# A change to a kernel

A Trainium2 kernel in raw Bass. Each change is traced through the code before it is run; then its result is given, and at the end why.

## The inputs

From the reference program:

~~~python
kernel_name = 'mk_adj_preln_d4_adj_r2_c7b0a1'
~~~

The reference program's inputs, by name, type and shape:

~~~text
x: float32 [8, 1024, 128]
adj: int32 [8, 1024, 1024]
L0_gnn_Wq: float32 [128, 128]
L0_gnn_bq: float32 [128]
L0_gnn_Wk: float32 [128, 128]
L0_gnn_bk: float32 [128]
L0_gnn_Wv: float32 [128, 128]
L0_gnn_bv: float32 [128]
L0_gnn_Wo: float32 [128, 128]
L0_gnn_bo: float32 [128]
L0_gnn_gamma: float32 [128]
L0_gnn_beta: float32 [128]
L1_gnn_weight: float32 [3, 128, 128]
L1_gnn_w_ih: float32 [384, 128]
L1_gnn_w_hh: float32 [384, 128]
L1_gnn_b_ih: float32 [384]
L1_gnn_b_hh: float32 [384]
L2_gnn_W: float32 [256, 128]
L2_gnn_b: float32 [128]
L3_gnn_w_rel1: float32 [2, 128, 128]
L3_gnn_w_root1: float32 [128, 128]
L3_gnn_b1: float32 [128]
L3_gnn_w_rel2: float32 [2, 128, 128]
L3_gnn_w_root2: float32 [128, 128]
L3_gnn_b2: float32 [128]
~~~

## The kernel

This version passes the check below. Parts that the changes do not touch are left out, as marked.

~~~python
import concourse.bass as bass
from concourse import mybir
from contextlib import ExitStack
P = 128
BATCH, NODES, DIM = 8, 1024, 128
TILES = NODES // P
HEADS = 4
HEAD = DIM // HEADS
HALF = 512
HALVES = NODES // HALF
PER_HALF = HALF // P
LAYERS = 3
CONVS = 2
GATES = 3
# ... lines 15 to 21 stand in the diff
RINGS = {"a": 4, "b": 3}
STREAM_A = (
    [(("a_stats", 0), 3), (("a_norm", 0), 5), (("a_q",), 3), (("a_k",), 3), (("a_v",), 2)],
    [(("a_step", s), 2.7) for s in range(STEPS + 2)],
    [(("a_rinv",), 2), (("a_y",), 3), (("a_stats", 1), 4), (("a_ynorm",), 4), (("a_gain",), 5),
     (("a_stats", 2), 4), (("a_norm", 1), 5)]
    + [w for layer in range(LAYERS) for w in (
        [(("a_gather", layer, j), 3.5) for j in range(HALVES)]
# ... lines 30 to 38 stand in the diff
def weave(a, b):
    whole_a, whole_b = sum(w for _, w in a), sum(w for _, w in b)
    order, at_a, at_b, a, b = [], 0.0, 0.0, list(a), list(b)
    while a or b:
        if a and (not b or at_a * whole_b <= at_b * whole_a):
            stage, w = a.pop(0)
            at_a += w
        else:
            stage, w = b.pop(0)
            at_b += w
        order.append(stage)
    return order
# ... lines 51 to 57 stand in the diff
    if name == "a_gather":
        return ["u" + rest]
    if name == "a_gates":
# ... lines 61 to 66 stand in the diff
        return [f"rank_{t}_{j}" for t in range(TILES) for j in range(HALVES)]
    if name == "b_cgather":
        return ["cu" + rest]
    if name == "b_conv":
        return ["cy" + rest]
    return []
def turn_table(order):
    table = {}
    for stream in RINGS:
        names = [n for stage in order if stage[0].startswith(stream) for n in turns_of(stage)]
        table.update((name, (stream, i)) for i, name in enumerate(names))
    return table
def program(nc, A, out):
    f32, f16, bf16 = mybir.dt.float32, mybir.dt.float16, mybir.dt.bfloat16
    i32, f8 = mybir.dt.int32, mybir.dt.float8e4
# ... lines 82 to 86 left out
    with ctx:
        def sb(name, shape, dt):
            return ctx.enter_context(nc.sbuf_tensor(name, shape, dt))
        def sem(name):
            s = ctx.enter_context(nc.semaphore(name))
            sems.append(s)
            return s
        sems = []
        ident = sb("ident", [P, P], f32)
        ident16 = sb("ident16", [P, P], f16)
        upto = sb("upto", [P, P], f16)
        ones16 = sb("ones16", [P, P], f16)
# ... lines 99 to 112 left out
        ones_row = sb("ones_row", [P, NODES], f16)
        slotnum = sb("slotnum", [P, SLOTS + 1], f32)
        raw = sb("raw", [P, 2, NODES], i32)
        edge = sb("edge", [P, TILES, NODES], f16)
        barred = edge[:, :, :].rearrange("p t n -> p (t n)").bitcast(bf16)\
            .rearrange("p (t n) -> p t n", t=TILES)
        edge1 = sb("edge1", [P, TILES, NODES], u8)
        ahead1 = sb("ahead1", [P, TILES, NODES], u8)
# ... lines 121 to 123 left out
        ahT = sb("ahT", [P, NODES], f32)
        h = sb("h", [P, TILES, DIM], f32)
        hT = sb("hT", [P, NODES], f32)
        high = sb("high", [P, TILES, DIM], f16)
        low = sb("low", [P, TILES, DIM], f16)
        ahigh = sb("ahigh", [P, TILES, DIM], f16)
        alow = sb("alow", [P, TILES, DIM], f16)
        stats = [sb(f"stats_{w}", [P, TILES, 6], f32) for w in "ab"]
        meanvar = [sb(f"meanvar_{w}", [P, TILES, 2], f32) for w in "ab"]
        rstd = [sb(f"rstd_{w}", [P, TILES], f32) for w in "ab"]
        shift = [sb(f"shift_{w}", [P, TILES], f32) for w in "ab"]
        ignored = sb("ignored", [P, NODES], f16)
        stack = sb("stack", [P, 2, HEADS, NODES], f16)
        qs, ks = stack[:, 0, :, :], stack[:, 1, :, :]
# ... lines 138 to 146 stand in the diff
        rinv = sb("rinv", [P, STEPS], f32)
        rwide = sb("rwide", [P, TILES, HEADS, HEAD], f32)
        qk32 = [attU, rwide[:, :, :, :].rearrange("p a b c -> p (a b c)")]
        uT = sb("uT", [P, NODES], f32)
        auT = attU
        gates = stack[:, :, :, :].rearrange("p a b c -> p (a b c)").bitcast(f32)\
            .rearrange("p (g n) -> p g n", g=8)
        R, X, Z, N = range(4)
        elu = sb("elu", [P, 4, HALF], f32)
        edgeT = sb("edgeT", [P, TILES, NODES], f16)
        onehot = sb("onehot", [P, 2, NODES], f16)
        maxrank = sb("maxrank", [P, TILES, HALVES], f32)
        slots_f = sb("slots_f", [P, TILES], f32)
        slots_all = sb("slots_all", [P, TILES], f32)
        first_f = sb("first_f", [1, TILES], f32)
        extra_i = sb("extra_i", [1, TILES], i32)
        first_i = sb("first_i", [1, TILES], i32)
        outdeg = sb("outdeg", [P, TILES], f32)
        maxdeg = sb("maxdeg", [P, 1], f32)
# ... lines 166 to 171 stand in the diff
        PT = AB[:, 2:4, :]
        O = ctx.enter_context(nc.psum_tensor("O", [P, HALF], f32))
        G = ctx.enter_context(nc.psum_tensor("G", [P, RINGS["b"], HALF], f32))
        const_loaded = sem("const_loaded")
        ident_set = sem("ident_set")
        wgate_made = sem("wgate_made")
        x_loaded = sem("x_loaded")
        raw_loaded = [sem(f"raw_loaded{i}") for i in range(2)]
        edge_ready, edge1_ready, barred_ready = sem("edge_ready"), sem("edge1_ready"), sem("barred_ready")
        outdeg_ready = sem("outdeg_ready")
        maxdeg_ready = sem("maxdeg_ready")
        filled = {w: [sem(f"filled_{w}{i}") for i in range(n)] for w, n in RINGS.items()}
        drained = {w: [sem(f"drained_{w}{i}") for i in range(n)] for w, n in RINGS.items()}
        stats_ready = [sem(f"stats_ready_{w}") for w in "ab"]
        meanvar_ready = [sem(f"meanvar_ready_{w}") for w in "ab"]
        var_ready = [sem(f"var_ready_{w}") for w in "ab"]
        rstd_ready = [sem(f"rstd_ready_{w}") for w in "ab"]
        shift_ready = [sem(f"shift_ready_{w}") for w in "ab"]
        ah_ready = sem("ah_ready")
        ynorm_ready, gain_step, ax_ready = sem("ynorm_ready"), sem("gain_step"), sem("ax_ready")
        ahead1_ready = sem("ahead1_ready")
        h_ready = sem("h_ready")
        high_ready, low_ready = sem("high_ready"), sem("low_ready")
        ahigh_ready, alow_ready = sem("ahigh_ready"), sem("alow_ready")
# ... lines 196 to 202 stand in the diff
        summed, sum_kept = sem("summed"), sem("sum_kept")
        rwide_ready = sem("rwide_ready")
        att_ready = sem("att_ready")
        act_gate = sem("act_gate")
        dve_gate = sem("dve_gate")
        edgeT_ready, rank_ready, slots_summed, slots_known, table_ready = (
            sem("edgeT_ready"), sem("rank_ready"), sem("slots_summed"), sem("slots_known"), sem("table_ready"))
        limit_step, limited = sem("limit_step"), sem("limited")
        onehot_ready = sem("onehot_ready")
# ... lines 212 to 217 stand in the diff
        dve_small = sem("dve_small")
        with nc.Block() as block:
            LOADS = [(wq, A["wqT"]), (wk, A["wkT"]), (wv, A["wvT"]), (wo, A["woT"]), (wih, A["wihT"]),
                     (whh, A["whhT"]), (wmsgT, A["wmsgT"]), (wpool, A["wpool"]), (wroot, A["wroot"]),
                     (wrel, A["wrel"]), (cols, A["cols"]), (rows, A["rows"])]
            @block.sync
            def _(sp):
                for dst, src in LOADS:
                    sp.dma_start(dst[tuple([slice(None)] * len(dst.shape))], src).then_inc(const_loaded, 16)
            @block.gpsimd
            def _(pool):
# ... lines 229 to 231 left out
                nc.gpsimd.memset(ones16[:, :], 1.0)
# ... lines 233 to 237 left out
                for m in (ident, ident16):
                    nc.gpsimd.affine_select(out=m[:, :], in_=m[:, :], compare_op=ALU.not_equal, fill=1.0,
                                            base=0, pattern=[[-1, P]], channel_multiplier=1).then_inc(ident_set, 1)
                nc.gpsimd.affine_select(out=upto[:, :], in_=upto[:, :], compare_op=ALU.is_gt, fill=1.0,
# ... lines 242 to 249 left out
            def _(dve):
                dve.wait_ge(const_loaded, 16 * len(LOADS))
                nc.vector.tensor_scalar(cols[:, BQ:BQ + 1], cols[:, BQ:BQ + 1], HEAD ** -0.5, None, op0=ALU.mult)
# ... lines 253 to 261 left out
        def stages(block, ahead, graph):
            ORDER = [stage for part in range(len(STREAM_A)) for stage in weave(
                STREAM_A[part] if ahead is not None else [], STREAM_B[part] if graph is not None else [])]
            TURN = turn_table(ORDER)
            BANKS = {"a": AB, "b": G}
            def halves(j):
                return slice(j * HALF, (j + 1) * HALF), slice(j * PER_HALF, (j + 1) * PER_HALF)
# ... lines 269 to 274 left out
            def wait_filled(eng, name):
                bank, before, full, _ = place_of(name)
                eng.wait_ge(full, before + 1)
                return bank
            def wait_drained(eng, *names):
                for name in names:
                    _, before, _, empty = place_of(name)
                    eng.wait_ge(empty, before + 1)
            def is_drained(ins, name):
                ins.then_inc(place_of(name)[3], 1)
# ... lines 285 to 287 left out
            @block.sync
            def _(sp):
                if graph is not None:
                    sp.dma_start(edge1[:, :, :], ahead1[:, :, :]).then_inc(edge1_ready, 16)
                if ahead is not None:
                    sp.dma_start(ax[:, :, :], A["x"][bass.ds(ahead, 1), :, :]
                                 .rearrange("o (t p) c -> p (o t) c", p=P)).then_inc(x_loaded, 16)
                    def load_tile(t):
                        if t >= 2:
                            sp.wait_ge(ahead1_ready, t - 1)
                            sp.wait_ge(barred_ready, t - 1)
                        sp.dma_start(raw[:, t % 2, :], A["adj"][bass.ds(ahead, 1), t * P:(t + 1) * P, :]
# ... lines 300 to 311 stand in the diff
                    wait_drained(sp, *(f"cnat{CONVS - 1}_{j}" for j in range(HALVES)))
                    sp.dma_start(out[bass.ds(graph, 1), :, :].rearrange("o (t p) c -> p (o t) c", p=P),
                                 h[:, :, :]).then_inc(stored, 16)
                    sp.wait_ge(stored, 16)
            @block.gpsimd
            def _(pool):
                def rstd_of(w, n):
                    pool.wait_ge(meanvar_ready[w], TILES * (n + 1))
                    nc.gpsimd.tensor_scalar(rstd[w][:, :], meanvar[w][:, :, 1], EPS, None,
                                            op0=ALU.add).then_inc(var_ready[w], 1)
                    pool.wait_ge(var_ready[w], n + 1)
                    nc.gpsimd.tensor_tensor(rstd[w][:, :], rstd[w][:, :], minus_half[:, :],
# ... lines 324 to 333 left out
                for stage in ORDER:
                    if stage[0] == "b_stats":
# ... lines 336 to 344 left out
                    elif stage == ("b_rank",):
# ... lines 346 to 349 left out
            def _(act):
                def affine(w, n, dst, src, func, done):
                    act.wait_ge(shift_ready[w], n + 1)
                    for t in range(TILES):
                        nc.scalar.activation(dst[:, t, :], src[:, t, :], func, scale=rstd[w][:, t:t + 1],
                                             bias=shift[w][:, t:t + 1]).then_inc(done, 1)
                def to_T(name, dst):
                    for j in range(HALVES):
                        bank = wait_filled(act, f"{name}_{j}")
                        is_drained(nc.scalar.activation(dst[:, halves(j)[0]], bank, ACT.Copy), f"{name}_{j}")
                def a_norm(n):
# ... lines 361 to 364 left out
                    to_T(f"ahT{n}", ahT)
                def a_part(i):
                    for j in range(HALVES):
                        act.wait_ge(qk32_ready, HALVES * i + j + 1)
                        nc.scalar.activation(parts[i][0][:, halves(j)[0]], qk32[i][:, halves(j)[0]],
                                             ACT.Copy).then_inc(part_high, 1)
                def a_step(s):
                    if s < STEPS:
                        act.wait_ge(masked_ready, s + 1)
                        if s >= 2:
                            act.wait_ge(turned[1], s - 1)
                        nc.scalar.activation(prob[:, s % 2, :], masked[:, s % 2, :], ACT.Exp, scale=-1.0,
                                             bias=negmax[:, s:s + 1], accum_out=rowsum[:, s:s + 1])\
                            .then_inc(probs_ready, 1)
# ... lines 379 to 384 stand in the diff
                                                 in_tiles(PT[:, j, :]), ACT.Copy).then_inc(probT_ready[j], 1)
                def a_outdeg(t):
                    act.wait_ge(edge_ready, t + 1)
                    if t:
                        act.wait_ge(outdeg_ready, t)
                    nc.scalar.activation(ignored[:, :], edge[:, t, :], ACT.Copy,
                                         accum_out=outdeg[:, t:t + 1]).then_inc(outdeg_ready, 1)
                def b_norm(n):
                    affine(1, n, h, x, ACT.Relu, h_ready)
                    act.wait_ge(h_ready, TILES * (n + 1))
                    nc.scalar.activation(high[:, :, :], h[:, :, :], ACT.Copy).then_inc(high_ready, 1)
                    to_T(f"hT{n}", hT)
                def a_gather(layer, j):
                    bank = wait_filled(act, f"u{layer}_{j}")
                    is_drained(nc.scalar.activation(auT[:, halves(j)[0]], bank, ACT.Copy), f"u{layer}_{j}")
                def a_gates(layer, j):
                    g = 4 * j
                    for name, place, func, b_ in (("r", R, ACT.Tanh, 0), ("hn", X, ACT.Identity, 2),
                                                  ("z", Z, ACT.Tanh, 1)):
                        bank = wait_filled(act, f"{name}{layer}_{j}")
                        is_drained(nc.scalar.activation(gates[:, g + place, :], bank, func, scale=0.5,
                                                        bias=half_b[:, b_:b_ + 1]), f"{name}{layer}_{j}")
                    wait_drained(act, f"in{layer}_{j}")
                    nc.scalar.activation(gates[:, g + N, :], gates[:, g + X, :], ACT.Tanh,
                                         bias=cols[:, BIH + 2:BIH + 3]).then_inc(act_gate, 1)
                def outdeg_tiles(layer, j):
                    k, n = layer * HALVES + j, LAYERS * HALVES
                    return range(TILES * k // n, TILES * (k + 1) // n)
                def high_of(dst, name, done):
                    for j in range(HALVES):
                        nc.scalar.activation(dst[:, halves(j)[1], :], in_tiles(wait_filled(act, f"{name}_{j}")),
                                             ACT.Copy).then_inc(done, 1)
                def a_edgeT():
                    if graph is not None:
                        act.wait_ge(pool_done, 1)
# ... lines 420 to 425 stand in the diff
                for stage in ORDER:
                    name, args = stage[0], stage[1:]
                    if name == "a_norm":
                        a_norm(*args)
                    elif name in ("a_q", "a_k"):
                        a_part("qk".index(name[2]))
                    elif name == "a_step":
                        a_step(*args)
                    elif name == "a_ynorm":
                        affine(0, 1, ah, ah, ACT.Identity, ynorm_ready)
                    elif name == "a_gather":
                        a_gather(*args)
                        for t in outdeg_tiles(*args):
                            a_outdeg(t)
                    elif name == "a_gates":
                        a_gates(*args)
                    elif name == "a_natural" and args[0] < LAYERS - 1:
                        high_of(ahigh, f"nat{args[0]}", ahigh_ready)
                    elif name == "a_edgeT":
# ... lines 445 to 450 stand in the diff
                        high_of(high, f"cnat{args[0]}", high_ready)
            @block.tensor
            def _(pe):
                def fill(name):
                    bank, before, _, empty = place_of(name)
                    if before:
                        pe.wait_ge(empty, before)
                    return bank
                def is_full(ins, name):
                    ins.then_inc(place_of(name)[2], 1)
                def turn_half(name, j, src):
                    bank = fill(name)
                    for t in range(PER_HALF):
                        last = nc.tensor.transpose(bank[:, t * P:(t + 1) * P], src(j * PER_HALF + t), ident[:, :])
                    is_full(last, name)
                def in_T(src):
                    return lambda t: src[:, t * P:(t + 1) * P]
                def gather(name, j, parts, mask):
                    bank = fill(name)
                    for t in range(TILES):
                        for k, part in enumerate(parts):
                            last = nc.tensor.matmul(bank, part[:, t, :], mask[:, t, halves(j)[0]],
                                                    start=(t == 0 and k == 0),
                                                    stop=(t == TILES - 1 and k == 1))
                    is_full(last, name)
                def a_norm(n):
                    for j in range(HALVES):
                        pe.wait_ge(ah_ready, TILES * n + PER_HALF * (j + 1))
                        turn_half(f"ahT{n}_{j}", j, lambda t: ah[:, t, :])
                def a_part(name, w):
                    for j in range(HALVES):
                        wait_drained(pe, f"ahT0_{j}")
                        bank = fill(f"{name}_{j}")
                        is_full(nc.tensor.matmul(bank, w[:, :], ahT[:, halves(j)[0]], start=True, stop=True),
                                f"{name}_{j}")
                def a_v():
                    for j in range(HALVES):
                        bank = fill(f"v_{j}")
                        for t in range(PER_HALF):
                            last = nc.tensor.matmul(bank[:, t * P:(t + 1) * P], in_T(ahT)(j * PER_HALF + t), wv[:, :],
                                                    start=True, stop=True)
# ... lines 492 to 499 stand in the diff
                        pe.wait_ge(masked_ready, s)
                    for j in range(HALVES):
                        last = nc.tensor.matmul(S[:, halves(j)[0]], qs[:, hd, t * P:(t + 1) * P],
                                                ks[:, hd, halves(j)[0]], start=True, stop=True)
                    last.then_inc(scores_ready, 1)
                def turn_probs(s):
                    pe.wait_ge(probs_ready, s + 1)
                    for j in range(2):
                        if s:
                            pe.wait_ge(probT_ready[j], s)
                        else:
                            pe.wait_ge(drained["a"][2 + j], used_before(("a_step", 0), "a", 2 + j))
                        for t in range(PER_HALF):
                            m = j * PER_HALF + t
                            last = nc.tensor.transpose(PT[:, j, t * P:(t + 1) * P],
                                                       prob[:, s % 2, m * P:(m + 1) * P], ident[:, :])
                        last.then_inc(turned[j], 1)
                def weigh(t):
# ... lines 518 to 521 left out
                    for j in range(2):
                        pe.wait_ge(probT_ready[j], HEADS * (t + 1))
                    for m in range(TILES):
                        for hd in range(HEADS):
                            last = nc.tensor.matmul(O[HEAD * hd:HEAD * (hd + 1), 0:P],
                                                    v[:, m, HEAD * hd:HEAD * (hd + 1)],
                                                    probT[:, (t * HEADS + hd) % RING, m, :],
                                                    start=(m == 0), stop=(m == TILES - 1))
                    last.then_inc(summed, 1)
                def a_step(s):
# ... lines 532 to 535 left out
                    if s > HEADS and s % HEADS == 1:
                        weigh(s // HEADS - 1)
                def a_rinv():
# ... lines 539 to 542 left out
                    for j in range(HALVES):
                        turn_half(f"rinvT_{j}", j, lambda t: rwide[:, t, :, :].rearrange("p a b -> p (a b)"))
                def a_y():
                    for j in range(HALVES):
                        pe.wait_ge(att_ready, j + 1)
                        bank = fill(f"y_{j}")
                        for t in range(PER_HALF):
                            last = nc.tensor.matmul(bank[:, t * P:(t + 1) * P], in_T(attU)(j * PER_HALF + t), wo[:, :],
                                                    start=True, stop=True)
                        is_full(last, f"y_{j}")
                def b_norm(n):
                    for j in range(HALVES):
                        pe.wait_ge(h_ready, TILES * n + PER_HALF * (j + 1))
                        turn_half(f"hT{n}_{j}", j, lambda t: h[:, t, :])
                def a_gather(layer, j):
# ... lines 558 to 560 left out
                    else:
                        wait_drained(pe, f"nat{layer - 1}_0", f"nat{layer - 1}_1")
                    gather(f"u{layer}_{j}", j, (ahigh, alow), edge)
                def a_gates(layer, j):
                    half = halves(j)[0]
# ... lines 566 to 568 left out
                    def gate(name, g, *sides):
                        bank = fill(f"{name}{layer}_{j}")
                        for k, (w, src) in enumerate(sides):
                            last = nc.tensor.matmul(bank, w[:, g * DIM:(g + 1) * DIM], src[:, half],
                                                    start=(k == 0), stop=(k == len(sides) - 1))
                        is_full(last, f"{name}{layer}_{j}")
# ... lines 575 to 579 left out
                def a_natural(layer):
                    for j in range(HALVES):
                        pe.wait_ge(dve_gate, (layer * HALVES + j + 1) * 4)
                        turn_half(f"nat{layer}_{j}", j, in_T(ahT))
                def a_edgeT():
                    pe.wait_ge(limited, 1)
                    for t in range(TILES):
                        bank = fill(f"edgeT_{t}").bitcast(f16)
                        for n in range(TILES):
                            last = nc.tensor.transpose(bank[:, n * P:(n + 1) * P], edge[:, n, t * P:(t + 1) * P],
                                                       ident16[:, :])
                        is_full(last, f"edgeT_{t}")
                def b_rank():
                    for t in range(TILES):
                        for j in range(HALVES):
                            bank = fill(f"rank_{t}_{j}")
                            is_full(nc.tensor.matmul(bank, upto[:, :], edgeT[:, t, halves(j)[0]],
# ... lines 597 to 600 left out
                def b_slot(i):
# ... lines 602 to 604 left out
                    for j in range(HALVES):
                        name = f"slot{i}_{j}"
                        is_full(pick(fill(name), i // FIXED, halves(j)[0], onehot[:, i % 2, :]), name)
                def b_extra():
                    for bank in range(HALVES):
                        pe.wait_ge(drained["b"][bank], used_before(("b_extra",), "b", bank))
                    pe.wait_ge(table_ready, 2)
                    for t in range(TILES):
                        extra = pe.value_load(extra_i[0:1, t:t + 1], min_val=0, max_val=SLOTS - FIXED)
                        first = pe.value_load(first_i[0:1, t:t + 1], min_val=0, max_val=(SLOTS - FIXED) * TILES)
                        with pe.If(extra > 0):
                            with pe.Fori(0, extra) as k:
                                pe.wait_ge(extra_ready, first + (k + 1))
                                for j in range(HALVES):
                                    pick(G[:, j, :], t, halves(j)[0], onehot[:, 0, :]).then_inc(picked[j], 1)
                    for j in range(HALVES):
                        pe.wait_ge(pooled[j], first + (extra + 1))
                def b_pool():
                    pe.wait_ge(pool_done, 1)
                    wait_drained(pe, "hT0_0", "hT0_1")
                    for j in range(HALVES):
                        bank = fill(f"pool_{j}")
                        for t in range(PER_HALF):
                            o, n = bank[:, t * P:(t + 1) * P], j * PER_HALF + t
                            nc.tensor.matmul(o, in_T(hT)(n), wpool[:, 0, :], start=True, stop=False)
                            last = nc.tensor.matmul(o, in_T(uT)(n), wpool[:, 1, :], start=False, stop=True)
# ... lines 631 to 642 stand in the diff
                    else:
                        wait_drained(pe, f"cnat{c - 1}_0", f"cnat{c - 1}_1")
                    gather(f"cu{c}_{j}", j, (high, low), edge1[:, :, :].bitcast(f8))
                def b_conv(c, j):
                    if c == 0:
                        wait_drained(pe, f"hT1_{j}")
                    wait_drained(pe, f"cu{c}_{j}")
                    bank, half = fill(f"cy{c}_{j}"), halves(j)[0]
                    nc.tensor.matmul(bank, wroot[:, c, :], hT[:, half], start=True, stop=False)
                    is_full(nc.tensor.matmul(bank, wrel[:, c, :], uT[:, half], start=False, stop=True), f"cy{c}_{j}")
                def b_cnatural(c):
                    for j in range(HALVES):
                        pe.wait_ge(elu_dve, (c * HALVES + j) * 2 + 2)
                        turn_half(f"cnat{c}_{j}", j, in_T(hT))
                for stage in ORDER:
# ... lines 658 to 676 left out
                    elif name == "a_natural":
                        a_natural(*args)
                    elif name == "a_edgeT":
                        a_edgeT()
                    elif name == "b_norm":
                        b_norm(*args)
                    elif name == "b_rank":
                        b_rank()
                    elif name == "b_slot":
                        b_slot(*args)
                    elif name == "b_extra":
                        b_extra()
                    elif name == "b_pool":
# ... lines 690 to 695 stand in the diff
                        b_conv(*args)
                    elif name == "b_cnatural":
                        b_cnatural(*args)
            @block.vector
            def _(dve):
                small = [0]
                def link(ins):
                    small[0] += 1
                    ins.then_inc(dve_small, 1)
                    dve.wait_ge(dve_small, small[0])
                def mean_and_var(w, n, src):
# ... lines 707 to 715 left out
                def add_row(name, dst, row):
                    for j in range(HALVES):
                        bank = wait_filled(dve, f"{name}_{j}")
                        is_drained(nc.vector.tensor_tensor(
                            dst[:, halves(j)[1], :], in_tiles(bank),
                            rows[:, row:row + 1, :].to_broadcast([P, PER_HALF, DIM]), op=ALU.add), f"{name}_{j}")
# ... lines 722 to 727 left out
                def a_part(i):
                    for j in range(HALVES):
                        half, name = halves(j)[0], f"{'qk'[i]}_{j}"
                        nc.vector.tensor_scalar(qk32[i][:, half], wait_filled(dve, name), (HEAD ** -0.5, 1.0)[i],
# ... lines 732 to 734 left out
                        is_drained(nc.vector.tensor_tensor(parts[i][1][:, half], qk32[i][:, half], parts[i][0][:, half],
                                                           op=ALU.subtract), name)
                def a_step(s):
                    if s < STEPS:
                        dve.wait_ge(scores_ready, s + 1)
                        dve.wait_ge(barred_ready, s // HEADS + 1)
                        if s >= 2:
                            dve.wait_ge(probs_ready, s - 1)
                        nc.vector.tensor_tensor_reduce(out=masked[:, s % 2, :], in0=S[:, :],
                                                       in1=barred[:, s // HEADS, :], scale=-1.0, scalar=3.0e38,
                                                       op0=ALU.add, op1=ALU.min,
                                                       accum_out=negmax[:, s:s + 1]).then_inc(masked_ready, 1)
                    if s > HEADS and s % HEADS == 2:
                        keep_sum(s // HEADS - 1)
                    if s >= HEADS and s % HEADS == 0:
                        t = s // HEADS - 1
# ... lines 751 to 755 left out
                def a_rinv():
                    keep_sum(TILES - 1)
                    dve.wait_ge(probs_ready, STEPS)
                    link(nc.vector.reciprocal(rinv[:, :], rowsum[:, :]))
                    nc.vector.tensor_copy(rwide[:, :, :, :].rearrange("p a b c -> p (a b) c"),
                                          rinv[:, :].unsqueeze(2).to_broadcast([P, STEPS, HEAD])).then_inc(rwide_ready, 1)
                    dve.wait_ge(sum_kept, TILES)
                    for j in range(HALVES):
                        half, name = halves(j)[0], f"rinvT_{j}"
# ... lines 765 to 768 left out
                def a_gain():
                    dve.wait_ge(ynorm_ready, TILES)
                    for src, row, op in ((ah, GAMMA, ALU.mult), (ah, BETA, ALU.add)):
                        link(nc.vector.tensor_tensor(ah[:, :, :], src[:, :, :],
                                                     rows[:, row:row + 1, :].to_broadcast([P, TILES, DIM]), op=op))
                    link(nc.vector.tensor_tensor(ax[:, :, :], ax[:, :, :], ah[:, :, :], op=ALU.add))
# ... lines 775 to 782 left out
                def b_norm(n):
# ... lines 784 to 787 left out
                def a_gates(layer, j):
                    g, half, step = 4 * j, halves(j)[0], (layer * HALVES + j) * 4
# ... lines 790 to 793 left out
                    is_drained(nc.vector.tensor_tensor(gates[:, g + X, :], gates[:, g + X, :],
# ... lines 795 to 805 left out
                def low_of(dst, highs, name, high_is, high_count):
                    for j in range(HALVES):
                        bank, tiles = in_tiles(wait_filled(dve, f"{name}_{j}")), halves(j)[1]
                        dve.wait_ge(high_is, high_count + j)
                        is_drained(nc.vector.tensor_tensor(dst[:, tiles, :], bank, highs[:, tiles, :],
                                                           op=ALU.subtract), f"{name}_{j}")
                def add_to(dst, src, name):
                    for j in range(HALVES):
                        bank, tiles = in_tiles(wait_filled(dve, f"{name}_{j}")), halves(j)[1]
                        is_drained(nc.vector.tensor_tensor(dst[:, tiles, :], src[:, tiles, :], bank, op=ALU.add),
                                   f"{name}_{j}")
                    wait_drained(dve, f"{name}_0", f"{name}_1")
                def a_limit():
                    last = f"u{LAYERS - 1}"
                    wait_filled(dve, f"{last}_0")
                    wait_filled(dve, f"{last}_1")
# ... lines 822 to 824 left out
                    link(nc.vector.tensor_copy(maxdeg_i[:, :], maxdeg_all[0:1, :]))
                    most = dve.value_load(maxdeg_i[0:1, 0:1], min_val=0, max_val=NODES)
# ... lines 827 to 835 left out
                def b_rank():
                    for t in range(TILES):
                        for j in range(HALVES):
                            here = edgeT[:, t, halves(j)[0]]
                            is_drained(nc.vector.tensor_tensor_reduce(
# ... lines 841 to 845 left out
                def b_table():
                    dve.wait_ge(slots_known, 1)
                    link(nc.vector.tensor_scalar(slots_all[0:1, :], slots_all[0:1, :], -float(FIXED), 0.0,
                                                 op0=ALU.add, op1=ALU.max))
                    link(nc.vector.tensor_tensor_scan(first_f[:, :], ones_row[0:1, 0:TILES], slots_all[0:1, :], 0.0,
# ... lines 851 to 854 left out
                    link(nc.vector.memset(uT[:, :], 0.0))
                    set_onehot(0)
                def set_onehot(i):
                    nc.vector.tensor_scalar(onehot[:, i % 2, :], edgeT[:, i // FIXED, :],
                                            slotnum[:, i % FIXED:i % FIXED + 1], None,
                                            op0=ALU.is_equal).then_inc(onehot_ready, 1)
                def b_slot(i):
                    if i + 1 < TILES * FIXED:
# ... lines 863 to 865 left out
                    for j in range(HALVES):
                        half, name = halves(j)[0], f"slot{i}_{j}"
                        if i:
                            wait_drained(dve, f"slot{i - 1}_{j}")
                        is_drained(nc.vector.tensor_tensor(uT[:, half], uT[:, half], wait_filled(dve, name),
                                                           op=ALU.max), name)
                def b_extra():
                    wait_drained(dve, *(f"slot{TILES * FIXED - 1}_{j}" for j in range(HALVES)))
# ... lines 874 to 876 left out
                    for t in range(TILES):
                        extra = dve.value_load(extra_i[0:1, t:t + 1], min_val=0, max_val=SLOTS - FIXED)
                        first = dve.value_load(first_i[0:1, t:t + 1], min_val=0, max_val=(SLOTS - FIXED) * TILES)
                        with dve.If(extra > 0):
                            with dve.Fori(0, extra) as k:
                                for j in range(HALVES):
                                    dve.wait_ge(pooled[j], first + (k + 1))
                                nc.vector.tensor_scalar(onehot[:, 0, :], edgeT[:, t, :],
                                                        slotnum[:, bass.ds(k + FIXED, 1)], None,
                                                        op0=ALU.is_equal).then_inc(extra_ready, 1)
                                for j in range(HALVES):
                                    half = halves(j)[0]
                                    dve.wait_ge(picked[j], first + (k + 1))
                                    nc.vector.tensor_tensor(uT[:, half], uT[:, half], G[:, j, :],
                                                            op=ALU.max).then_inc(pooled[j], 1)
                    for j in range(HALVES):
                        dve.wait_ge(pooled[j], first + (extra + 1))
                    dve.sem_inc(pool_done, 1)
                def b_pool():
                    add_row("pool", h, BPOOL)
                    wait_drained(dve, "pool_0", "pool_1")
# ... lines 898 to 911 stand in the diff
                    bank = wait_filled(dve, name)
                    nc.vector.tensor_scalar(elu[:, 2 * j, :], bank, bias, 0.0, op0=ALU.add,
                                            op1=ALU.min).then_inc(elu_dve, 1)
                    is_drained(nc.vector.tensor_scalar(elu[:, 2 * j + 1, :], bank, bias, 0.0, op0=ALU.add,
                                                       op1=ALU.max), name)
                    wait_drained(dve, name)
                    dve.wait_ge(elu_act, c * HALVES + j + 1)
                    nc.vector.scalar_tensor_tensor(hT[:, half], elu[:, 2 * j, :], -1.0, elu[:, 2 * j + 1, :],
                                                   op0=ALU.add, op1=ALU.add).then_inc(elu_dve, 1)
                for stage in ORDER:
                    name, args = stage[0], stage[1:]
                    if name == "a_stats":
# ... lines 924 to 926 left out
                    elif name in ("a_q", "a_k"):
                        a_part("qk".index(name[2]))
# ... lines 929 to 942 left out
                    elif name == "a_natural":
                        if args[0] < LAYERS - 1:
                            low_of(alow, ahigh, f"nat{args[0]}", ahigh_ready, 2 + HALVES * args[0])
                        else:
                            add_to(ax, ax, f"nat{args[0]}")
                    elif name == "a_limit":
                        a_limit()
                    elif name == "b_stats":
                        mean_and_var(1, args[0], x)
                    elif name == "b_norm":
                        b_norm(*args)
                    elif name == "b_rank":
                        b_rank()
                    elif name == "b_table":
                        b_table()
                    elif name == "b_slot":
                        b_slot(*args)
                    elif name == "b_extra":
                        b_extra()
                    elif name == "b_pool":
                        b_pool()
                    elif name == "b_degree":
                        b_degree()
# ... lines 966 to 984 left out
def kernel(**inputs):
# ... lines 986 to 991 left out
    layout = {
# ... lines 993 to 997 left out
        "wroot": np.stack([a["L3_gnn_w_root1"], a["L3_gnn_w_root2"]], 1),
        "wrel": np.stack([a["L3_gnn_w_rel1"][1], a["L3_gnn_w_rel2"][1]], 1),
        "cols": np.concatenate([column_blocks(a[n]) for n in (
            "L0_gnn_bq", "L0_gnn_bk", "L1_gnn_b_ih", "L1_gnn_b_hh", "L3_gnn_b1", "L3_gnn_b2")], 1),
        "rows": np.broadcast_to(np.stack([a[n] for n in (
# ... lines 1003 to 1010 left out
    out = nc.dram_tensor("out_0_dram", (BATCH, NODES, DIM), mybir.dt.float32, kind="ExternalOutput").ap()
# ... lines 1012 to 1014 left out
~~~

## The check

Each version is built for the chip and then run in the instruction-level simulator with its race detector on. The run must end, and the outputs must be finite and agree with the reference within bounds. A version can fail by a data race, a semaphore race, a deadlock, NaN or inf, wrong values, a read of memory that it has not written, or a refusal by the build. The simulator fills memory that was never written with NaN and refuses most reads of bytes that still belong to an earlier tile.

## Change 1, to the kernel above

~~~diff
--- before.py
+++ after.py
@@ -15,7 +15,7 @@
 STEPS = TILES * HEADS
 RING = 5
 SLOTS = 25
-FIXED = 5
+FIXED = 6
 BIG = 2.0 ** 100
 EPS = 1e-5
 F8_ONE = 0x38
@@ -30,9 +30,10 @@
         + [(("a_gates", layer, j), 6) for j in range(HALVES)] + [(("a_natural", layer), 3)])]
     + [(("a_limit",), 1), (("a_edgeT",), 4)])
 STREAM_B = (
-    [(("b_stats", 0), 3), (("b_rank",), 9), (("b_norm", 0), 5), (("b_table",), 2)],
+    [(("b_stats", 0), 3), (("b_rank",), 9), (("b_norm", 0), 5), (("b_table",), 2),
+     (("b_degree",), 5)],
     [(("b_slot", i), 2.3) for i in range(TILES * FIXED)],
-    [(("b_extra",), 12), (("b_pool",), 5), (("b_stats", 1), 3), (("b_degree",), 4), (("b_norm", 1), 5)]
+    [(("b_extra",), 12), (("b_pool",), 5), (("b_stats", 1), 3), (("b_degrec",), 3), (("b_norm", 1), 5)]
     + [w for c in range(CONVS) for w in (
         [(("b_cgather", c, j), 3.5) for j in range(HALVES)] + [(("b_conv", c, j), 3) for j in range(HALVES)]
         + [(("b_cnatural", c), 3)])])
@@ -51,7 +52,7 @@
 def turns_of(stage):
     name, rest = stage[0], "_".join(map(str, stage[1:]))
     both = {"a_norm": "ahT" + rest, "a_q": "q", "a_k": "k", "a_v": "v", "a_rinv": "rinvT", "a_y": "y",
-            "b_norm": "hT" + rest, "a_natural": "nat" + rest, "b_pool": "pool", "b_degree": "deg",
+            "b_norm": "hT" + rest, "a_natural": "nat" + rest, "b_pool": "pool", "b_degrec": "degrec",
             "b_cnatural": "cnat" + rest}
     if name in both:
         return [f"{both[name]}_{j}" for j in range(HALVES)]
@@ -61,6 +62,8 @@
         return [g + rest for g in ("r", "hn", "in", "z")]
     if name == "a_edgeT":
         return [f"edgeT_{t}" for t in range(TILES)]
+    if name == "b_degree":
+        return ["degcol"]
     if name == "b_slot":
         return [f"slot{rest}_{j}" for j in range(HALVES)]
     if name == "b_rank":
@@ -138,9 +141,10 @@
         v = sb("v", [P, TILES, DIM], f32)
         masked = sb("masked", [P, 2, NODES], f32)
         prob = sb("prob", [P, 2, NODES], f32)
-        parts = [[masked[:, i, :].bitcast(f16)[:, a * NODES:(a + 1) * NODES] for a in range(2)]
-                 for i in range(2)]
         probT = sb("probT", [P, RING, TILES, P], f32)
+        all_parts = probT[:, RING - 2:RING, :, :].rearrange("p a t n -> p (a t n)").bitcast(f16)\
+            .rearrange("p (a n) -> p a n", a=4)
+        parts = [[all_parts[:, 2 * i + a, :] for a in range(2)] for i in range(2)]
         negmax = sb("negmax", [P, STEPS], f32)
         rowsum = sb("rowsum", [P, STEPS], f32)
         attU = sb("attU", [P, NODES], f32)
@@ -166,6 +170,8 @@
         maxdeg_all = sb("maxdeg_all", [P, 1], f32)
         maxdeg_i = sb("maxdeg_i", [1, 1], i32)
         count = ignored
+        deg = sb("deg", [P, TILES], f32)
+        degwide = elu[:, 0:2, :].rearrange("p a b -> p (a b)").rearrange("p (t c) -> p t c", t=TILES)
         degrec = sb("degrec", [P, NODES], f32)
         AB = ctx.enter_context(nc.psum_tensor("AB", [P, RINGS["a"], HALF], f32))
         S = AB[:, 0:2, :].rearrange("p a b -> p (a b)")
@@ -196,7 +202,7 @@
         hT_ready = sem("hT_ready")
         qk32_ready = sem("qk32_ready")
         part_high = sem("part_high")
-        stacked = sem("stacked")
+        stacked = [sem(f"stacked{hd}") for hd in range(HEADS)]
         scores_ready, masked_ready, probs_ready = sem("scores_ready"), sem("masked_ready"), sem("probs_ready")
         turned = [sem(f"turned{i}") for i in range(2)]
         probT_ready = [sem(f"probT_ready{i}") for i in range(2)]
@@ -212,6 +218,7 @@
         extra_ready = sem("extra_ready")
         pooled = [sem(f"pooled{i}") for i in range(HALVES)]
         picked = [sem(f"picked{i}") for i in range(HALVES)]
+        degwide_ready = sem("degwide_ready")
         pool_done = sem("pool_done")
         elu_dve, elu_act = sem("elu_dve"), sem("elu_act")
         stored = sem("stored")
@@ -300,12 +307,12 @@
                                      .rearrange("o p m -> p (o m)")).then_inc(raw_loaded[t % 2], 16)
                     load_tile(0)
                     load_tile(1)
-                    for i, dst in enumerate((qs, ks)):
-                        wait_drained(sp, *(f"{'qk'[i]}_{j}" for j in range(HALVES)))
-                        for rows_, part in enumerate(((0, 1, 0, 1), (0, 0, 1, 1))[i]):
-                            for hd in range(HEADS):
-                                sp.dma_start(dst[HEAD * rows_:HEAD * (rows_ + 1), hd, :],
-                                             parts[i][part][HEAD * hd:HEAD * (hd + 1), :]).then_inc(stacked, 16)
+                    wait_drained(sp, *(f"{w}_{j}" for w in "qk" for j in range(HALVES)))
+                    for hd in range(HEADS):
+                        for block_, (q_part, k_part) in enumerate(((0, 0), (1, 0), (0, 1), (1, 1))):
+                            sp.dma_start(stack[HEAD * block_:HEAD * (block_ + 1), :, hd, :],
+                                         all_parts[HEAD * hd:HEAD * (hd + 1), q_part:2 + k_part + 1:2 + k_part - q_part, :])\
+                                .then_inc(stacked[hd], 16)
                     for t in range(2, TILES):
                         load_tile(t)
                 if graph is not None:
@@ -379,6 +386,9 @@
                     if 1 <= s <= STEPS:
                         for j in range(2):
                             act.wait_ge(turned[j], s)
+                            if s == RING - 1:
+                                for hd in range(HEADS):
+                                    act.wait_ge(stacked[hd], 16 * 4)
                             if s > RING:
                                 act.wait_ge(summed, (s - 1 - RING) // HEADS + 1)
                             nc.scalar.activation(probT[:, (s - 1) % RING, j * PER_HALF:(j + 1) * PER_HALF, :],
@@ -420,6 +430,8 @@
                     for t in range(TILES):
                         bank = wait_filled(act, f"edgeT_{t}")
                         is_drained(nc.scalar.activation(edgeT[:, t, :], bank.bitcast(f16), ACT.Copy), f"edgeT_{t}")
+                def b_degrec():
+                    to_T("degrec", degrec)
                 def b_conv(c, j):
                     act.wait_ge(elu_dve, (c * HALVES + j) * 2 + 1)
                     nc.scalar.activation(elu[:, 2 * j, :], elu[:, 2 * j, :], ACT.Exp).then_inc(elu_act, 1)
@@ -445,6 +457,8 @@
                         a_edgeT()
                     elif name == "b_norm":
                         b_norm(*args)
+                    elif name == "b_degrec":
+                        b_degrec()
                     elif name == "b_conv":
                         b_conv(*args)
                     elif name == "b_cnatural" and args[0] < CONVS - 1:
@@ -492,8 +506,9 @@
                         is_full(last, f"v_{j}")
                 def scores(s):
                     t, hd = s // HEADS, s % HEADS
+                    if s < HEADS:
+                        pe.wait_ge(stacked[hd], 16 * 4)
                     if s == 0:
-                        pe.wait_ge(stacked, 16 * 2 * 4 * HEADS)
                         for bank in (0, 1):
                             pe.wait_ge(drained["a"][bank], used_before(("a_step", 0), "a", bank))
                     else:
@@ -631,12 +646,16 @@
                         is_full(last, f"pool_{j}")
                 def b_degree():
                     pe.wait_ge(edge1_ready, 16)
-                    for j in range(HALVES):
-                        bank = fill(f"deg_{j}")
-                        for t in range(TILES):
-                            last = nc.tensor.matmul(bank, ones16[:, :], edge1[:, t, halves(j)[0]].bitcast(f8),
-                                                    start=(t == 0), stop=(t == TILES - 1))
-                        is_full(last, f"deg_{j}")
+                    bank = fill("degcol")
+                    for t in range(TILES):
+                        for n in range(TILES):
+                            last = nc.tensor.matmul(bank[:, t:t + 1], edge1[:, n, t * P:(t + 1) * P].bitcast(f8),
+                                                    ones16[:, 0:1], start=(n == 0), stop=(n == TILES - 1))
+                    is_full(last, "degcol")
+                def b_degrec():
+                    pe.wait_ge(degwide_ready, 1)
+                    for j in range(HALVES):
+                        turn_half(f"degrec_{j}", j, lambda t: degwide[:, t, :])
                 def b_cgather(c, j):
                     if c == 0:
                         pe.wait_ge(low_ready, 2)
@@ -690,6 +709,8 @@
                         b_pool()
                     elif name == "b_degree":
                         b_degree()
+                    elif name == "b_degrec":
+                        b_degrec()
                     elif name == "b_cgather":
                         b_cgather(*args)
                     elif name == "b_conv":
@@ -898,14 +919,15 @@
                     link(nc.vector.scalar_tensor_tensor(x[:, :, :], h[:, :, :], 0.0, x[:, :, :],
                                                         op0=ALU.max, op1=ALU.add))
                 def b_degree():
-                    for j in range(HALVES):
-                        bank = wait_filled(dve, f"deg_{j}")
-                        is_drained(nc.vector.tensor_scalar(degrec[:, halves(j)[0]], bank, 1.0, None, op0=ALU.max),
-                                   f"deg_{j}")
-                    wait_drained(dve, "deg_0", "deg_1")
-                    link(nc.vector.reciprocal(degrec[:, :], degrec[:, :]))
+                    is_drained(nc.vector.tensor_scalar(deg[:, :], wait_filled(dve, "degcol")[:, 0:TILES], 1.0, None,
+                                                       op0=ALU.max), "degcol")
+                    wait_drained(dve, "degcol")
+                    link(nc.vector.reciprocal(deg[:, :], deg[:, :]))
+                    nc.vector.tensor_copy(degwide[:, :, :],
+                                          deg[:, :].unsqueeze(2).to_broadcast([P, TILES, P])).then_inc(degwide_ready, 1)
                 def b_cgather(c, j):
                     bank, half = wait_filled(dve, f"cu{c}_{j}"), halves(j)[0]
+                    wait_drained(dve, f"degrec_{j}")
                     is_drained(nc.vector.tensor_tensor(uT[:, half], bank, degrec[:, half], op=ALU.mult), f"cu{c}_{j}")
                 def b_conv(c, j):
                     bias, half, name = cols[:, BCONV + c:BCONV + c + 1], halves(j)[0], f"cy{c}_{j}"
~~~

### Trace

1. Hunks in order.
- `FIXED` 5 → 6: slot stages, `slotnum` columns, bounds of `extra_i` and `first_i`.
- `STREAM_B`: `b_degree` moves to the end of part 0; `b_degrec` is new in part 2.
- `turns_of`: one turn `degcol`, two turns `degrec_j`, on the three banks of `G`.
- `parts` moves from `masked` into slots 3 and 4 of `probT`, as `all_parts`.
- `deg` [P, 8] f32 is new; `degwide` aliases `elu[:, 0:2, :]`.
- `stacked` becomes four semaphores; `degwide_ready` is new.
- SP: 16 two-plane DMAs into `stack` in place of 32.
- ACT: waits on `stacked` at `s == RING - 1`; new `b_degrec`.
- PE: per-head waits in `scores`, new `b_degree` and `b_degrec`, dispatch line.
- DVE: new `b_degree`, and a wait in `b_cgather`.

2. `FIXED`. The slot stages are i = 0..47; `i // FIXED` runs 0..7 and `i % FIXED` 0..5. `edgeT` has 8 tiles and `slotnum` 26 columns. In `b_extra`, k reaches at most 18, so `k + FIXED` is at most 24, inside 26. `first` is bounded by 19 * 8 = 152, and both loads compute the bound from `FIXED`. `b_table` subtracts `float(FIXED)`. Does the one-hot parity change? The last slot, 47, uses plane 1 and 46 uses plane 0, the same parity as 39 and 38 before; the extra loop writes plane 0 after `wait_drained(dve, slot47_j)`, which comes after slot 46's matmuls on in-order PE. A node with fewer than six neighbours gets an all-zero one-hot column and 0, and `uT` starts at 0 with relu inputs, so max is unchanged. Closed.

3. Turns on `G`. `turn_table` enumerates names from `ORDER`: rank 16 turns, hT0 2, `degcol` 1, slots 96, then pool, degrec, hT1 and the convolution names. `degcol` shifts every later bank by one, but `fill`, `wait_filled` and `is_drained` all go through `place_of`, and `b_extra` asks `used_before` for banks 0 and 1. Its raw use of those banks ends at `pe.wait_ge(pooled[j], first + (extra + 1))`, before PE fills `pool_0`. Each turn must drain once: `degcol` by DVE's `tensor_scalar`, `degrec_j` by ACT's `to_T`. Both exist, once each. The helper bodies of `place_of` and `used_before` are left out; they are not changed.

4. PE `b_degree`. `edge1` is loaded by SP's first DMA, and PE waits `edge1_ready` at 16, its full count. That DMA waits on nothing of this stage, so the earlier position cannot block on it. PE still passes this wait before `b_cgather`, so the gather keeps its order. The matmul takes `edge1[:, n, t*P:(t+1)*P]` as f8 stationary [128, 128] and `ones16[:, 0:1]` as f16 moving [128, 1], giving [128, 1] at column t. The earlier form had the same two dtypes in swapped roles, neither being fp32; the Trainium skill does not give a rule against this mix. Could `start` of column t+1 damage column t? The PSUM page says a first matmul clears written-bits over the whole bank, not data. Column t is complete at n = 7 before column t+1 starts, so nothing accumulates onto it later. The output is one fp32 column, inside one bank. `ones16` is memset by Pool at set-up.

5. Values of `degcol`. out[m, t] = sum over n, p of `edge1[p, n, t*128+m]`, the column sum of node t*128+m. The removed form put the same column sum at column t*128+m on every partition. DVE takes max with 1, reads `[:, 0:TILES]` only (the eight written columns), waits its own drain, and links the reciprocal before `tensor_copy` reads `deg`. `degwide[p, t, c]` = 1/deg[p, t]. PE transposes tile t: out[c, p] = 1/deg[p, t], landing at column t*128+p; for j = 1, t = 4..7 lands at 512 onward through `halves(1)`. `degrec` is thus the same array as before.

6. Life of `degwide`. Shape: two planes of 512 fp32 = 1024 = 8 * 128. It is written in part 0 and read by PE in part 2. Who else writes `elu` between? The printed writers are DVE and ACT `b_conv`. `b_conv(0, 0)` writes planes 0 and 1, just where `degwide` lies. Can it start before PE's transposes end? DVE runs `b_cgather(0, 0)` and `(0, 1)` first, and each holds `wait_drained(dve, f"degrec_{j}")`. ACT drains `degrec_j` only after `wait_filled`, which PE's last transpose of that half raises. Both halves are therefore read before plane 0 or 1 is overwritten. ACT's in-place Exp on `elu` waits for DVE through `elu_dve`. In `a_gates`, some DVE lines are left out; the printed ones use `gates`. Closed on what is printed.

7. `degrec` itself. ACT writes it; DVE reads half j after the drain wait of half j. The wait is on `empty` at `before + 1`; later turns of the bank only raise it, and the next fill waits for that same drain, so no other increment can satisfy it early. The removed DVE `link` on `degrec` leaves no reader dangling. The `deg_{j}` names disappear from the printed waits too.

8. `parts` in `probT`. Slots 3..4 hold 2 * 1024 fp32 = 4096 f16, four planes of 1024: q high, q low, k high, k low. ACT writes the high planes, DVE the low. First overwriting write: slot `(s - 1) % 5 == 3` at s = 4. `RING - 1` is 4, and the added waits stand before that activation, inside the j loop, for all four heads at 64. At s = 1, 2, 3 slots 0..2 are written, outside the alias. Slot 4 follows at s = 5 on the same engine. Does PE read slots 3 or 4 of stale data? The first `weigh` needs `probT_ready` 4, i.e. slots 0..3 rewritten. Does the vanished `masked` alias leave any wait missing? `masked` is written at s = 0 after `scores_ready` 1 and no longer holds parts. Closed.

9. Stack DMAs. The slices: (0,0) gives 0:3:2 → planes 0, 2; (1,0) 1:3:1 → 1, 2; (0,1) 0:4:3 → 0, 3; (1,1) 1:4:2 → 1, 3. Old q rows 0,1,0,1 and k rows 0,0,1,1 match. Source [32, 2, 1024] and destination `stack[32 rows, :, hd, :]` [32, 2, 1024], both f16. Partition moves are only in dim 0, as the DMA page requires. SP waits for all four q/k drains first; each drain is DVE's subtract, issued after ACT's high plane by the `part_high` chain (its wait is in omitted lines, unchanged).

10. Semaphore counts. Four DMAs of 16 per head give 64, and both PE and ACT wait for exactly 64. The DMA page warns that intermediate values of a shared semaphore tell nothing; only the full total is used here. PE's s = 0..3 waits cover heads 0..3; later steps reuse the same heads. `gates`, which alias `stack`, are written only after all scores.

11. Deadlock. No new wait refers to a later stage in `ORDER`: `degwide_ready` comes from part 0, the degrec drains come before `b_cgather`. SP's q/k wait still precedes loading tiles 2 onward, while scores need only tile 0's `barred` for the first four steps. ACT's stack wait at s = 4 depends on SP alone, which already finished for heads 0..3 when PE scored. Space grows by 32 bytes of `deg`; semaphores by four.

12. Weighing. No fault is established. The riskiest access is `degwide` lying in `elu` under `b_conv(0, 0)`; `wait_drained(dve, f"degrec_{j}")` in both preceding gathers closes it. The `probT` alias is closed by the waits at `s == RING - 1`. What remains is builder acceptance of the stepped slice and f8 stationary operand, both seemingly ordinary. The forecast is a pass.

Verdict before the run: it passes the check (chance of passing: 88 in 100).

### Result

The version passed the check.

## Why change 1 passed

A near version failed with a data race:

~~~text
RaceCondition: Single-core race (core 0)
WRITE(masked) without proper synchronization with prior op READ(masked) that updates stacked1 to 16, but this WRITE only waited on stacked1 >= 0. The prior op is SDMA packets on HWDGE queue of SP (qSPDynamicHW) engines 0,1,2,3,4,5,6,7,8,9,10,11,12,13,14,15 (#19 on engine 0).
Prior Instruction I-169 :  SP DMACopy out=[dt.float16@stack_set+1024:[[8192, 32], [4096, 2], [1, 1024]]] in=[dt.float16@masked_set+131072:[[4096, 32], [2048, 2], [1, 1024]]] queue=qSPDynamicHW mode=Copy oob_is_err=True cce_op=AluOpType.bypass single_packet=False ant_dge_precooked=False  update:S[stacked1]+=16
[cut]
~~~

From that version to this one:

~~~diff
--- before.py
+++ after.py
@@ -142,8 +142,8 @@
         masked = sb("masked", [P, 2, NODES], f32)
         prob = sb("prob", [P, 2, NODES], f32)
-        parts = [[masked[:, i, :].bitcast(f16)[:, a * NODES:(a + 1) * NODES] for a in range(2)]
-                 for i in range(2)]
-        all_parts = masked[:, :, :].rearrange("p a n -> p (a n)").bitcast(f16).rearrange("p (a n) -> p a n", a=4)
         probT = sb("probT", [P, RING, TILES, P], f32)
+        all_parts = probT[:, RING - 2:RING, :, :].rearrange("p a t n -> p (a t n)").bitcast(f16)\
+            .rearrange("p (a n) -> p a n", a=4)
+        parts = [[all_parts[:, 2 * i + a, :] for a in range(2)] for i in range(2)]
         negmax = sb("negmax", [P, STEPS], f32)
         rowsum = sb("rowsum", [P, STEPS], f32)
@@ -387,4 +387,7 @@
                         for j in range(2):
                             act.wait_ge(turned[j], s)
+                            if s == RING - 1:
+                                for hd in range(HEADS):
+                                    act.wait_ge(stacked[hd], 16 * 4)
                             if s > RING:
                                 act.wait_ge(summed, (s - 1 - RING) // HEADS + 1)
~~~

The easiest place to break is the home of the f16 parts while the stack DMAs still read them. `scores(0)` now waits only for `stacked[0]`, so DVE's step 0 write of `masked[:, 0, :]` can run while heads 1 to 3 are still being copied.

The near version kept `all_parts` in `masked`. Its message names I-169, which reads `masked` from element 131072 = 32 * 4096 (head 1's rows), with a step of 2048, so planes 0 and 2. It writes `stack` at element 1024, which is head 1. The WRITE had waited only for `stacked1 >= 0`; it is likely the `tensor_tensor_reduce` at s = 0, whose output covers f16 planes 0 and 1.

Here the parts lie in `probT[:, RING - 2:RING, :, :]`. The steps s = 1 to 3 write slots 0 to 2. Slot 3 is first written at s = 4, after `act.wait_ge(stacked[hd], 16 * 4)` for all four heads. PE's own head waits, reached through `masked_ready` 5, seem to give the same order; leaving the ACT wait out was not run. The rule, from the code and the message: a compute instruction may rewrite bytes that a DMA reads only once its engine knows that DMA complete, here by the DMA's completion count.

On a chip. No chip run of this version is shown, and a pass in the simulator leaves that open.

The trace in hindsight. The forecast was right. Step 8 decided it: slots 3 and 4, first write at s = 4, all four heads waited for, and `masked` "no longer holds parts". Step 12 ranked `degwide` as riskier, while the near run broke at the parts.

Step 3 is false in "`degcol` shifts every later bank by one". That holds for the slot turns. `FIXED` also adds 96 - 80 = 16 slot turns, so the pool and later turns move by 17, which is two banks of three. Its conclusion stands, since the banks come from `place_of`.

Steps 3, 6 and 9 lean in part on left-out lines (`place_of`, the DVE gate lines, the `part_high` chain). The pass settles step 12's doubt about the build accepting the stepped slice and the f8 stationary operand.

To carry over. When one completion semaphore is split per head so that work starts earlier, list every buffer the remaining DMAs still read. Check that its next writer waits for all of the heads, not just the first.
